# A change to a kernel

A Trainium2 kernel in Tile for eight cores. Each change is traced through the code before it is run; then its result is given, and at the end why.

## The inputs

From the reference program:

~~~python
kernel_name = 'mk_hybrid_d1_jaxref_r8_379b2b'
~~~

The reference program's inputs, by name, type and shape, before any split over the cores:

~~~text
L0_attn_a_x: bfloat16 [4, 512, 128]
L0_attn_a_Wq: bfloat16 [128, 128]
L0_attn_a_Wk: bfloat16 [128, 128]
L0_attn_a_Wv: bfloat16 [128, 128]
L0_attn_a_Wo: bfloat16 [128, 128]
L0_attn_a_bo: bfloat16 [128]
L0_attn_b_A: bfloat16 [256, 16]
L0_attn_b_Bm: bfloat16 [256, 16]
L0_attn_b_Cm: bfloat16 [16, 256]
L0_attn_b_Dv: bfloat16 [256]
L0_attn_b_W_dt: bfloat16 [256, 1]
L0_attn_b_conv_w: bfloat16 [256, 1, 3]
L0_attn_b_W_in: bfloat16 [512, 128]
L0_attn_b_W_out: bfloat16 [128, 256]
L0_ffn_Wg: bfloat16 [8, 128]
L0_ffn_bg: bfloat16 [8]
L0_ffn_bias: bfloat16 [8]
L0_ffn_W1: bfloat16 [8, 512, 128]
L0_ffn_b1: bfloat16 [8, 512]
L0_ffn_W2: bfloat16 [8, 128, 512]
L0_ffn_b2: bfloat16 [8, 128]
L0_ffn_Ws1: bfloat16 [512, 128]
L0_ffn_bs1: bfloat16 [512]
L0_ffn_Ws2: bfloat16 [128, 512]
L0_ffn_bs2: bfloat16 [128]
~~~

## The kernel

This version passes the check below. Parts that the changes do not touch are left out, as marked.

~~~python
import ml_dtypes
import numpy as np
from concourse import bass, mybir
from concourse.kernels.custom_comms.operand import DstId, remote_transfer
from concourse.libnrt import (
    PhysicalAddress,
    get_dma_mask_from_physical,
    logical_to_physical_core_id,
)
BF = mybir.dt.bfloat16
F32 = mybir.dt.float32
AF = mybir.ActivationFunctionType
OP = mybir.AluOpType
AX = mybir.AxisListType
EPS = 1e-5
THR = 1.0
K_ID, K_NEG, K_HM, K_DM, K_N = 0, 128, 256, 272, 288
C_I0, C_I1, C_COS1, C_SIN1, C_N1 = 0, 128, 256, 768, 1280
D_COS2, D_SIN2, D_SOB, D_SPA, D_SOA, D_SPB, D_SIG, D_N2 = 0, 384, 768, 770, 772, 774, 776, 784
SLOTS = ((3, 1), (0, 1), (2, 0), (3, 2), (1, 0))
def input_shard_spec():
    return {"L0_attn_a_x": (("core_a", "core_b"), None, None)}
# ... lines 23 to 36 left out
        def table(fn, slots):
            pos = np.concatenate([SLOTS[i][s] * 128 + np.arange(128, dtype=np.float32) for i in slots])
            return fn(pos[None, :] * inv[(np.arange(128) % 8) // 2][:, None])
# ... lines 40 to 55 left out
def send_arms(tc):
    for arm in tc.SwitchCoreId([mybir.EngineType.Pool], n=512):
        rank = arm.logical % 8
        base = arm.logical - rank
        def to(r, base=base, arm=arm):
            dst = logical_to_physical_core_id(base + r, arm.node_id_4, trn_type="TRN2")
            pa = PhysicalAddress.from_phys(dst)
            src = logical_to_physical_core_id(arm.logical, arm.node_id_4, trn_type="TRN2")
            mask = get_dma_mask_from_physical(src, dst)
            return DstId(rid=pa.rid, pnc=pa.pnc), [1 << b for b in range(16) if mask >> b & 1]
        yield rank, to
def kernel(tc, ins, outs):
# ... lines 68 to 70 left out
    P = lambda n: ins["L0_attn_a_" + n]
    S = lambda n: ins["L0_attn_b_" + n]
# ... lines 73 to 77 left out
    ydr = nc.dram_tensor("ydr", [4, 512, 128], BF)
    V, A, G, T, SP = nc.vector, nc.scalar, nc.gpsimd, nc.tensor, nc.sync
# ... lines 80 to 90 left out
    ):
        cnt = [0]
        def big():
            cnt[0] += 1
            return pbig.tile([128, 1024], F32, name=f"big{cnt[0]}", tag="big")
        turn, held = [0, 0], [False]
        def sm(j, dt=F32):
            cnt[0] += 1
            skip(j)
            k = 1 if held[0] and j == 0 else turn[j]
            return ((psa0, psa1), (psb0, psb1))[j][k].tile(
                [128, 512 if dt == F32 else 1024], dt, name=f"s{cnt[0]}", tag=f"s{j}{k}"
            )
        def skip(j):
            turn[j] = 1 - turn[j]
        def W(shape, dt, name):
            return wp.tile(shape, dt, name=name)
        def mm(o, l, r, st=True, sp=True):
            return T.matmul(o, lhsT=l, rhs=r, start=st, stop=sp, skip_group_check=True)
# ... lines 110 to 115 left out
        W2T = W([128, 4, 9, 128], BF, "W2T")
        WinT = W([128, 512], BF, "WinT")
        w0 = W([128, 9, 512], BF, "w0")
        WoutT = W([128, 2, 128], BF, "WoutT")
# ... lines 120 to 130 left out
        for a in range(3):
# ... lines 132 to 134 left out
            )
        SP.dma_start_transpose(out=WinT[:].unsqueeze(1), in_=S("W_in")[:, :])
        SP.dma_start_transpose(out=WoutT[:], in_=S("W_out")[:, :])
        SP.dma_start_transpose(out=CmT[:], in_=S("Cm")[:, :])
# ... lines 139 to 144 left out
        A.dma_start(out=c1[:], in_=kc1[bass.ds(s_ * 128, 128), :])
        A.preload_act_table(AF.Exp)
        A.dma_start(out=c2[:], in_=kc2[bass.ds(s_ * 128, 128), :])
        G.dma_start(out=kc[:], in_=kc0[:, :])
        boB = W([128, 128], BF, "boB")
        G.dma_start(out=boB[:], in_=P("bo")[:].partition_broadcast(128))
        Wgn = W([8, 128], BF, "Wgn")
        G.dma_start(out=Wgn[:], in_=Fi("Wg")[:, :])
        gb = W([8, 2], BF, "gb")
        G.dma_start(out=gb[:, 0:1], in_=Fi("bg")[:].unsqueeze(1))
        G.dma_start(out=gb[:, 1:2], in_=Fi("bias")[:].unsqueeze(1))
# ... lines 156 to 158 left out
        V.memset(wz[:], 0.0)
        warm = sm(1)
        def keep_warm(n, to=None):
            for _ in range(n):
                mm((to or warm)[:, 0:512], wz[:, 0:128], wz[:])
        keep_warm(9)
        b2z = W([128, 128], BF, "b2z")
        V.memset(b2z[:], 0.0)
# ... lines 167 to 170 left out
        QA = W([128, 16, 256], BF, "QA")
        QB = W([128, 16, 128], BF, "QB")
        KL = W([128, 256], BF, "KL")
        KH = W([128, 2, 256], BF, "KH")
# ... lines 175 to 178 left out
        A.copy(out=QA[0:64, 8:16, :], in_=wz[0:64, 0:256].unsqueeze(1).to_broadcast([64, 8, 256]))
        gram = sm(1)
        for i in range(2):
            mm(gram[:, i * 128 : (i + 1) * 128], wT[:, i, :], wT[:, i, :])
        gsq = W([128, 256], BF, "gsq")
        A.activation(out=gsq[:], in_=gram[:, 0:256], func=AF.Square)
        A.copy(out=QB[0:64, 8:16, :], in_=wz[0:64, 0:128].unsqueeze(1).to_broadcast([64, 8, 128]))
        ST = {}
        def stats_tile(e, tag, nb):
            st = ST[tag] = W([128, nb, 9], F32, f"st{tag}")
            e.memset(st[:], 0.0)
            e.memset(st[:, :, 8:9], 128 * EPS)
        for tag in ("a0", "a1"):
            stats_tile(V, tag, 2)
        def stats(src, nb, tag, between=None):
            st = ST[tag]
            mv = tp.tile([128, nb, 2], F32, name=f"mv{tag}", tag=f"mv{nb}")
            rs = tp.tile([128, nb], F32, name=f"rs{tag}", tag=f"rs{nb}")
            for j in range(nb):
                V.bn_stats(out=st[:, j, 0:6], in_=src[:, j, :])
            if between:
                between()
            for j in range(nb):
                V.bn_aggr(out=mv[:, j, :], in_=st[:, j, :])
            G.tensor_tensor(out=rs[:], in0=mv[:, :, 1], in1=mhalf[:, 0:nb], op=OP.pow)
            return mv, rs
        def normed(dst, src, mv, rs, j):
            return V.tensor_scalar(
                out=dst, in0=src, scalar1=mv[:, j, 0:1], scalar2=rs[:, j : j + 1], op0=OP.subtract, op1=OP.mult
            )
        ident = kc[:, K_ID : K_ID + 128]
        lo = stats(xb[:, 0:2, :], 2, "a0")
        hi = stats(xb[:, 2:4, :], 2, "a1")
        HM = W([128, 16, 128], BF, "HM")
        G.tensor_copy(out=HM[:], in_=kc[:, K_HM : K_HM + 16].unsqueeze(2).to_broadcast([128, 16, 128]))
        AB = W([128, 2, 2, 16], BF, "AB")
        G.dma_start(out=AB[:, 0], in_=S("A")[:, :].rearrange("(a p) n -> p a n", p=128))
        G.dma_start(out=AB[:, 1], in_=S("Bm")[:, :].rearrange("(a p) n -> p a n", p=128))
        Wdt = W([128, 2, 2], BF, "Wdt")
        G.dma_start(out=Wdt[:, 0, :], in_=S("W_dt")[:, :].rearrange("(a p) o -> p (a o)", p=128))
        xh = W([128, 4, 128], BF, "xh")
        def norm_in(*blocks):
            for b in blocks:
                normed(xh[:, b, :], xb[:, b, :], *(lo, hi)[b // 2], b % 2)
# ... lines 223 to 225 left out
        V.tensor_scalar(out=wR[:, :, :, 0], in0=wv[:, :, :, 1], scalar1=-1.0, scalar2=None, op0=OP.mult)
        V.tensor_copy(out=wR[:, :, :, 1], in_=wv[:, :, :, 0])
        norm_in(3, 2)
        wq, wk = wT[:, 0, :], wT[:, 1, :]
        wqr, wkr = (wR[:, i].rearrange("p i t -> p (i t)") for i in range(2))
        sg = W([128, 2], F32, "sg")
        V.tensor_copy(out=sg[:], in_=c2[:, D_SIG : D_SIG + 2])
        for i in range(2):
            V.tensor_copy(out=Va[:, 3 + i, :, 8:9], in_=sg[:, i : i + 1].unsqueeze(1).to_broadcast([128, 16, 1]))
        Fq = sm(1)
        for i in range(2):
            mm(Fq[:, i * 16 : (i + 1) * 16], gsq[:, i * 128 : (i + 1) * 128], kc[:, K_HM : K_HM + 16], i == 0, True)
# ... lines 238 to 243 left out
        xs1 = big()
        xs2 = sm(0)
        for i in (1, 0, 2, 3, 4):
            o = xs1[:, i * 128 : (i + 1) * 128] if i < 3 else xs2[:, (i - 3) * 128 : (i - 2) * 128]
# ... lines 248 to 253 left out
        )
        Ft = sm(1)
        mm(Ft[0:1, 0:32], ones[:], Fm[:].rearrange("p i h -> p (i h)"))
        xT1 = W([128, 384], BF, "xT1")
        xT2 = W([128, 256], BF, "xT2")
        A.copy(out=xT1[:], in_=xs1[:, 0:384])
        V.tensor_copy(out=xT2[:], in_=xs2[:, 0:256])
        V.tensor_copy(out=Fs[:], in_=Ft[0:1, 0:32])
# ... lines 262 to 264 left out
        V.tensor_scalar(out=ok[:], in0=ok[:], scalar1=THR, scalar2=None, op0=OP.is_le)
        V.tensor_reduce(out=safe[:], in_=ok[:], axis=AX.X, op=OP.min)
        qk1 = W([128, 512], BF, "qk1")
        q2 = W([128, 128], BF, "q2")
        pr1, pm1, pq2 = sm(1), big(), big()
        for pp, a, b in ((pr1, wqr, wkr), (pm1, wq, wk)):
            mm(pp[:, 0:256], a, xT1[:, 0:256])
            mm(pp[:, 256:512], b, xT1[:, 128:384])
        for o, a, b in ((0, wqr, wkr), (512, wq, wk)):
            mm(pq2[:, o : o + 128], a, xT2[:, 0:128])
            mm(pq2[:, o + 128 : o + 384], b, xT2[:, 0:256])
        vp = sm(0)
        for i, xv in enumerate((xT1[:, 128:256], xT1[:, 256:384], xT2[:, 0:128], xT2[:, 128:256])):
            mm(vp[:, i * 128 : (i + 1) * 128], xv, wT[:, 2, :])
# ... lines 279 to 281 left out
        A.copy(out=r1[0][:], in_=pr1[:])
        V.tensor_tensor(out=r1[1][:], in0=pm1[:, 0:512], in1=c1[:, C_COS1 : C_COS1 + 512], op=OP.mult)
# ... lines 284 to 287 left out
        V.tensor_tensor(out=r1[2][:], in0=r1[0][:], in1=c1[:, C_SIN1 : C_SIN1 + 512], op=OP.mult)
        V.tensor_tensor(out=qk1[:], in0=r1[1][:], in1=r1[2][:], op=OP.add)
        A.copy(out=r2[0][:], in_=pq2[:, 0:384])
        A.copy(out=r2[1][:], in_=pq2[:, 512:896])
        G.tensor_copy(out=KH[:, 0, :], in_=qk1[:, 256:512])
        G.dma_start(out=Wdt[:, 1, :], in_=S("Dv")[:].rearrange("(a p) -> p a", p=128))
        cwB = W([128, 256, 3], BF, "cwB")
        G.dma_start(
            out=cwB[:].rearrange("p e k -> p (e k)"),
            in_=S("conv_w")[:, :, :].rearrange("e o k -> (e o k)").partition_broadcast(128),
        )
        DvB = W([128, 256], BF, "DvB")
        G.dma_start(out=DvB[:], in_=S("Dv")[:].partition_broadcast(128))
        Winn = W([128, 2, 128], BF, "Winn")
        G.dma_start(out=Winn[:], in_=S("W_in")[256:512, :].rearrange("(a p) d -> p a d", p=128))
        def rope2():
            V.tensor_tensor(out=r2[2][:], in0=r2[0][:], in1=c2[:, D_SIN2 : D_SIN2 + 384], op=OP.mult)
            V.tensor_tensor(out=r2[3][:], in0=r2[1][:], in1=c2[:, D_COS2 : D_COS2 + 384], op=OP.mult)
            V.tensor_tensor(out=q2[:], in0=r2[2][:, 0:128], in1=r2[3][:, 0:128], op=OP.add)
            V.tensor_tensor(out=KL[0:64, :], in0=r2[2][0:64, 128:384], in1=r2[3][0:64, 128:384], op=OP.add)
            V.tensor_tensor(out=KH[64:128, 1, :], in0=r2[2][64:128, 128:384], in1=r2[3][64:128, 128:384], op=OP.add)
        def half(h0):
            return slice(0, 64) if h0 < 8 else slice(64, 128)
        def maskA(h0, n):
            r = half(h0)
            V.tensor_tensor(
                out=QA[r, h0 : h0 + n, :].rearrange("p h (b c) -> p h b c", b=2),
                in0=qk1[r, 0:256].rearrange("p (b c) -> p b c", b=2).unsqueeze(1).to_broadcast([64, n, 2, 128]),
                in1=HM[r, h0 : h0 + n, :].unsqueeze(2).to_broadcast([64, n, 2, 128]),
                op=OP.mult,
            )
        def maskB(h0, n):
            r = half(h0)
            V.tensor_tensor(
                out=QB[r, h0 : h0 + n, :], in0=q2[r, :].unsqueeze(1).to_broadcast([64, n, 128]),
                in1=HM[r, h0 : h0 + n, :], op=OP.mult,
            )
# ... lines 325 to 330 left out
        def softexp(sp, name):
            pT = pp_.tile([128, 8, 128], BF, name=name, tag="pT")
            n = 8 // len(sp)
            for i, t in enumerate(sp):
                A.activation(
                    out=pT[:, i * n : (i + 1) * n, :].rearrange("p u c -> p (u c)"), in_=t[:], func=AF.Exp, scale=0.125
                )
            return pT
        def score_tiles(i):
            return [sm(1), sm(1)] if i % 3 == 2 else [big()]
        def unit(sp, u):
            n = 8 // len(sp)
            return sp[u // n][:, u % n * 128 : (u % n + 1) * 128]
        def scoresA(g, mid):
            sp = score_tiles(g)
            for i in range(4):
                if i == 2:
                    mid()
                h = 4 * g + i
                kk = keys[h // 8]
                mm(unit(sp, 2 * i), kk[K_A], QA[:, h, 128:256], True, False)
                mm(unit(sp, 2 * i), ident, neg, False, True)
                mm(unit(sp, 2 * i + 1), kk[K_O2], QA[:, h, 0:128])
            return sp
        def valuesA(g, pT):
            for i in range(4):
                h = 4 * g + i
                mm(oA[:, :, h, :], pT[:, 2 * i + 1, :], Va[:, 3:5, h, :], g == 0 and i == 0, False)
                mm(oA[:, 0, h, :], pT[:, 2 * i, :], Va[:, 0, h, :], False, True)
        keysB = (K_A, K_B, K_O1)
        def scoresB(g, mid):
            sp = score_tiles(4 + g)
            for i in range(8):
                if i == 4:
                    mid()
                h, k = divmod(8 * g + i, 3)
                mm(unit(sp, i), keys[h // 8][keysB[k]], QB[:, h, :], True, k != 1)
                if k == 1:
                    mm(unit(sp, i), ident, neg, False, True)
            return sp
        def valuesB(g, pT):
            for i in range(8):
                h, k = divmod(8 * g + i, 3)
                mm(oB[:, h, :], pT[:, i, :], Va[:, k, h, :], False, k == 2)
# ... lines 375 to 379 left out
        def gate_weights():
            V.tensor_copy(out=gc[:], in_=Wgn[:, 0:1])
            V.tensor_scalar(out=Wg2[:], in0=Wgn[:], scalar1=gc[:], scalar2=None, op0=OP.subtract)
            V.tensor_tensor(out=Wg2[:, 0:1], in0=gb[:, 0:1], in1=gb[:, 1:2], op=OP.add)
        def gate_weights_T():
            pt = sm(0, BF)
            T.transpose(out=pt[:, 0:8], in_=Wg2[:], identity=ident[0:8, 0:8])
            V.tensor_copy(out=WgT[:], in_=pt[:, 0:8])
        A.copy(out=Va[:, 0, :, 0:8], in_=vh(0))
        for i in range(2):
            A.activation(out=Va[:, 3 + i, :, 0:8], in_=vh(1), func=AF.Copy, scale=sg[:, i : i + 1])
        A.copy(out=Va[:, 1:3, :, 0:8], in_=vp[:, 256:512].rearrange("p (b h d) -> p b h d", b=2, h=16))
        def true_max():
            MA = W([128, 256], BF, "MA")
            MB = W([128, 512], BF, "MB")
# ... lines 395 to 398 left out
            maskB(8, 8)
            pt = sm(1, BF)
            T.transpose(out=pt[:, 0:128], in_=neg, identity=ident)
            V.memset(MB[:], 0.0)
            V.tensor_copy(out=MA[:, 0:128], in_=pt[:, 0:128])
            V.tensor_copy(out=MB[:, 256:384], in_=pt[:, 0:128])
            for o, c in ((MA, 1), (MB, 0)):
                V.tensor_scalar(
                    out=o[:, 128:256], in0=sg[:, c : c + 1].to_broadcast([128, 128]), scalar1=-80000.0, scalar2=None,
                    op0=OP.mult,
                )
# ... lines 410 to 419 left out
            for g in range(8):
# ... lines 421 to 428 left out
                )
            V.tensor_scalar(out=mx[:, 2, :], in0=mx[:, 0, :], scalar1=sg[:, 0:1], scalar2=None, op0=OP.mult)
            V.scalar_tensor_tensor(
                out=mx[:, 2, :], in0=mx[:, 1, :], scalar=sg[:, 1:2], in1=mx[:, 2, :], op0=OP.mult, op1=OP.add
            )
            MT = W([128, 3, 128], BF, "MT")
            V.memset(MT[:], 0.0)
            for c, h in ((64, 0), (0, 8)):
                V.tensor_scalar(out=MT[:, :, c : c + 8], in0=mx[:, :, h : h + 8], scalar1=-1.0, scalar2=None, op0=OP.mult)
                V.scalar_tensor_tensor(
                    out=MT[:, :, c + 8 : c + 16], in0=mx[:, :, h : h + 8], scalar=-1.0, in1=MT[:, :, c : c + 8],
                    op0=OP.mult, op1=OP.subtract,
                )
            pt = sm(1, BF)
            for i in range(3):
                T.transpose(out=pt[:, i * 128 : (i + 1) * 128], in_=MT[:, i, :], identity=ident)
# ... lines 445 to 467 left out
        ov = psa0.tile([128, 512], F32, name="ov", tag="s00")
# ... lines 469 to 475 left out
        def frames():
            tags = ("f00", "f01", "s0", "s1", "f10", "f11")
            st = W([128, 6, 9], F32, "stn")
            G.memset(st[:], 0.0)
            G.memset(st[:, :, 8:9], 128 * EPS)
            for i, tag in enumerate(tags):
                ST[tag] = st[:, i : i + 1, :]
            for f in range(2):
                for j in range(2):
                    G.memset(xt[f][j][:, 0:1], 1.0)
                    G.memset(wr[f][j][:], 0.0)
                    G.memset(wr[f][j][:, 8:9], 1.0)
        def post_attn(j):
            rec = tp.tile([128, 16, 1], F32, name=f"rec{j}", tag="rec")
            at = tp.tile([128, 128], BF, name=f"at{j}", tag="at")
            if j == 0:
                o = oA[:, 0]
            else:
                tot = W([128, 16, 9], F32, "tot")
                V.tensor_tensor(out=tot[:], in0=oB, in1=obs[:], op=OP.add)
                o = tot[:]
            V.reciprocal(out=rec[:], in_=o[:, :, 8:9])
            V.tensor_tensor(
                out=at[:].rearrange("p (h d) -> p h d", h=16), in0=o[:, :, 0:8], in1=rec[:].to_broadcast([128, 16, 8]),
                op=OP.mult,
            )
            if j == 0:
                V.tensor_copy(out=obs[:], in_=oA[:, 1])
            yield
            pt = sm(j, BF)
            T.transpose(out=pt[:, 0:128], in_=at[:], identity=ident)
            atT = tp.tile([128, 128], BF, name=f"atT{j}", tag="atT")
            V.tensor_copy(out=atT[:], in_=pt[:, 0:128])
            yield
            po = sm(j)
            b0, b1 = SLOTS[3 if j else 1]
            mm(po[:, 0:128], c1[:, C_I0 : C_I0 + 128], xb[:, b0, :], True, False)
            mm(po[:, 0:128], c1[:, C_I1 : C_I1 + 128], xb[:, b1, :], False, False)
            mm(po[:, 0:128], atT[:], wT[:, 3, :], False, True)
            V.tensor_tensor(out=x1[:, j, :], in0=po[:, 0:128], in1=boB[:], op=OP.add)
        class FFN:
            def __init__(self, f, j, xin, xout):
                self.f, self.j, self.xin, self.xout = f, j, xin, xout
                self.tag = f"{f}{j}"
                self.hs, self.hb, self.po = {}, {}, {}
                self.side = []
            def norm(self):
                f, j = self.f, self.j
                mv, rs = stats(self.xin[:, j : j + 1, :], 1, "f" + self.tag)
                yield
                normed(xt[f][j][:, 1:128], self.xin[:, j, 1:128], mv, rs, 0)
                yield
                pt = sm(j, BF)
                T.transpose(out=pt[:, 0:128], in_=xt[f][j][:], identity=ident)
                self.xT = W([128, 128], BF, f"xT{self.tag}")
                V.tensor_copy(out=self.xT[:], in_=pt[:, 0:128])
            def logits(self):
                j = self.j
                lg = sm(j)
                mm(lg[:, 0:8], self.xT[:], WgT[:])
                self.ls = tp.tile([128, 8], F32, name=f"ls{self.tag}", tag="ls")
                self.m8 = tp.tile([128, 8], F32, name=f"m8{self.tag}", tag="m8")
                V.tensor_copy(out=self.ls[:], in_=lg[:, 0:8])
                V.max(out=self.m8[:], in_=self.ls[:])
            def gates_a(self):
                self.th = th = tp.tile([128, 8], F32, name=f"th{self.tag}", tag="th")
                A.activation(out=th[:], in_=self.ls[:], func=AF.Tanh, scale=0.5)
            def gates_parts(self):
                f, j, th = self.f, self.j, self.th
                self.wf = W([128, 8], F32, f"wf{self.tag}")
                self.sum = W([128, 128], F32, f"acc{self.tag}")
                V.tensor_scalar(out=th[:], in0=th[:], scalar1=0.5, scalar2=0.5, op0=OP.mult, op1=OP.add)
                yield
                V.scalar_tensor_tensor(
                    out=self.wf[:], in0=self.ls[:], scalar=self.m8[:, 1:2], in1=th[:], op0=OP.is_ge, op1=OP.mult
                )
                yield
                V.tensor_copy(out=wr[f][j][:, 0:8], in_=self.wf[:])
            def gates(self):
                for _ in self.gates_parts():
                    pass
            def gates_T(self):
                f, j = self.f, self.j
                pw = sm(1 - j, BF)
                T.transpose(out=pw[:, 0:128], in_=wr[f][j][:], identity=ident)
                self.wrT = W([128, 128], BF, f"wrT{self.tag}")
                V.tensor_copy(out=self.wrT[:], in_=pw[:, 0:128])
            def up(self, g):
                self.up_mm(g)
                self.up_act(g)
            def up_mm(self, g, lo=0, hi=8):
                hb = self.hb[g] = big()
                for i, (e, t) in enumerate(groups[g]):
                    if lo <= i < hi:
                        mm(hb[:, i * 128 : (i + 1) * 128], W1p[:, e, t * 128 : (t + 1) * 128], self.xT[:])
            def up_act(self, g, lo=0, hi=8):
                hi, hb = min(hi, len(groups[g])), self.hb[g]
                if lo == 0:
                    self.ht = hp.tile([128, 8, 128], BF, name=f"h{self.tag}{g}", tag="h")
                ht = self.ht
                A.activation(
                    out=ht[:, lo:hi, :].rearrange("p i c -> p (i c)"), in_=hb[:, lo * 128 : hi * 128], func=AF.Gelu
                )
                for i in range(lo, hi):
                    self.hs[groups[g][i]] = ht[:, i, :]
            def mm(self, g, swap=False, apart=False, only=None):
                if g not in self.po:
                    po = sm(self.j ^ swap)
                    self.po[g] = [po[:, 0:128], (big() if apart else po)[:, 128:256]]
                es = [e for e, t in groups[g] if t == 3]
                for i, e in enumerate(es):
                    for t in range(4) if only in (None, i) else ():
                        mm(self.po[g][i], self.hs[e, t], W2T[:, t, e, :], t == 0 and (apart or not i), t == 3 and e != 8)
            def last(self):
                po = self.po[4][0]
                mm(po, self.wrT[:], b2z[:], False, not self.side)
                for s in self.side:
                    mm(po, ident, s[:], False, s is self.side[-1])
            def acc_side(self, g, only=None):
                po = self.po[g]
                for i, e in enumerate([e for e, t in groups[g] if t == 3]):
                    if only not in (None, i):
                        continue
                    s = W([128, 128], BF, f"sd{self.tag}{e}")
                    A.activation(
                        out=s[:], in_=po[i], func=AF.Copy, scale=self.wf[:, e : e + 1]
                    )
                    self.side.append(s)
            def acc(self, g, only=None):
                j, po = self.j, self.po[g]
                for i, e in enumerate([e for e, t in groups[g] if t == 3]):
                    if only not in (None, i):
                        continue
                    o, w = po[i], self.wf[:, e : e + 1] if e < 8 else None
                    if e == 8:
                        V.tensor_tensor(out=self.xout[:, j, :], in0=o, in1=self.sum[:], op=OP.add)
                    elif e == 1 and j == 0:
                        self.odd = W([128, 128], F32, f"odd{self.tag}")
                        V.tensor_scalar(out=self.odd[:], in0=o, scalar1=w, scalar2=None, op0=OP.mult)
                    else:
                        s = self.odd if e % 2 and j == 0 else self.sum
                        V.scalar_tensor_tensor(
                            out=s[:], in0=o, scalar=w, in1=s[:] if e else self.xin[:, j, :], op0=OP.mult, op1=OP.add
                        )
            def fold(self):
                V.tensor_tensor(out=self.sum[:], in0=self.sum[:], in1=self.odd[:], op=OP.add)
        x2 = W([128, 2, 128], F32, "x2")
        x3 = W([128, 2, 128], F32, "x3")
        x4 = W([128, 2, 128], BF, "x4")
        f1 = [FFN(0, j, x1, x2) for j in range(2)]
        f2 = [FFN(1, j, x3, x4) for j in range(2)]
        def weights1():
            for a in range(9):
                V.tensor_tensor(out=W1p[:, a, :], in0=W1T[:, a, :], in1=w0[:, a, :], op=OP.subtract)
                if a in (1, 4, 6, 7):
                    b = {1: 0, 4: 2, 6: 5, 7: 7}[a]
                    G.dma_start(
                        out=W1p[0:1, b : a + 1, :].rearrange("p e h -> p (e h)"),
                        in_=Fi("b1")[b : a + 1, :].rearrange("e h -> (e h)").unsqueeze(0),
                    )
                elif a == 8:
                    G.dma_start(out=W1p[0:1, 8, :], in_=Fi("bs1")[:].unsqueeze(0))
                yield
        def chain(*gens):
            for g in gens:
                if callable(g):
                    g()
                    yield
                else:
                    yield from g
                    yield
        Wc = W([128, 4, 256], BF, "Wc")
        WoH = W([128, 2, 128], BF, "WoH")
        wm = W([128, 1], F32, "wm")
        Wa = W([128, 128], BF, "Wa")
        Wgm = W([128, 128], BF, "Wgm")
        M1 = W([128, 128], BF, "M1")
        CmO = W([96, 128], BF, "CmO")
        CmR = W([128, 2, 96], BF, "CmR")
        zt = W([128, 2, 128], BF, "zt")
        zT = W([128, 2, 130], BF, "zT")
        stt = W([96, 2, 128], F32, "stt")
        mt = [W([96, 128], BF, f"mt{j}") for j in range(2)]
        EDG = [W([128, 128], BF, f"edg{j}") for j in range(2)]
        SPt = [W([96, 4], F32, f"spt{j}") for j in range(2)]
        su = [W([96, 128], F32, f"su{j}") for j in range(2)]
        ini = W([96, 2], F32, "ini")
        car = W([96, 1], F32, "car")
        wmR = W([128, 128], BF, "wmR")
        def weights2():
            WdR = W([128, 2, 128], BF, "WdR")
            WdB = W([128, 2, 16], BF, "WdB")
            DvW = W([128, 2, 128], BF, "DvW")
            G.tensor_copy(out=WdR[:], in_=Wdt[:, 0, :].unsqueeze(2).to_broadcast([128, 2, 128]))
            G.tensor_tensor(
                out=WdB[:], in0=AB[:, 1, :, :], in1=Wdt[:, 0, :].unsqueeze(2).to_broadcast([128, 2, 16]), op=OP.mult
            )
            yield
            G.tensor_tensor(
                out=DvW[:], in0=Winn[:], in1=Wdt[:, 1, :].unsqueeze(2).to_broadcast([128, 2, 128]), op=OP.mult
            )
            G.memset(Wa[:], 0.0)
            G.memset(Wgm[:], 0.0)
            G.memset(CmR[:], 0.0)
            G.tensor_copy(
                out=CmR[:].rearrange("p a (k n) -> p a k n", k=3)[:, :, :, 0:16],
                in_=CmT[:].unsqueeze(2).to_broadcast([128, 2, 3, 16]),
            )
            G.memset(zT[:], 0.0)
            yield
            V.tensor_reduce(out=wm[:], in_=WinT[:, 256:512], axis=AX.X, op=OP.add)
            V.tensor_scalar(out=wm[:], in0=wm[:], scalar1=1.0 / 256, scalar2=None, op0=OP.mult)
            yield
            pw = sm(0)
            for a in range(2):
                mm(pw[:, 0:16], WdR[:, a, :], AB[:, 0, a, :], a == 0, a == 1)
            for a in range(2):
                mm(pw[:, 16:32], Winn[:, a, :], WdB[:, a, :], False, a == 1)
            for a in range(2):
                mm(pw[:, 128:256], DvW[:, a, :], WoutT[:, a, :], False, a == 1)
            for a in range(2):
                mm(pw[0:96, 256:384], CmR[:, a, :], WoutT[:, a, :], False, a == 1)
            yield
            V.tensor_copy(out=Wgm[:, 0:16], in_=pw[:, 16:32])
            V.tensor_scalar(
                out=Wa[:, 0:96].rearrange("p (k n) -> p k n", k=3)[:, :, 0:16],
                in0=pw[:, 0:16].unsqueeze(1).to_broadcast([128, 3, 16]), scalar1=wm[:], scalar2=None, op0=OP.mult,
            )
            yield
            A.copy(out=M1[:], in_=pw[:, 128:256])
            A.copy(out=CmO[:], in_=pw[0:96, 256:384])
            yield
            for j in range(2):
                G.memset(EDG[j][:], 0.0)
                G.memset(SPt[j][:], 0.0)
                G.memset(su[j][:], 0.0)
            G.memset(SPt[0][0:16, 1:2], 1.0)
            G.memset(SPt[1][0:64, 0:1], 1.0)
            G.memset(car[:], 1.0)
            G.memset(ini[:], 0.0)
            for r in (32, 64):
                G.memset(ini[r : r + 16, 1:2], 1.0)
                G.tensor_copy(out=ini[r : r + 16, 0:1], in_=sg[r : r + 16, 0:1])
            G.tensor_copy(out=wmR[:], in_=wm[:].to_broadcast([128, 128]))
            for k in range(3):
                G.tensor_tensor(out=Wc[:, k, :], in0=WinT[:, 0:256], in1=cwB[:, :, k], op=OP.mult)
            G.tensor_tensor(out=Wc[:, 3, :], in0=WinT[:, 256:512], in1=DvB[:], op=OP.mult)
            G.tensor_tensor(out=Wc[:, 1, :], in0=Wc[:, 1, :], in1=Wc[:, 3, :], op=OP.subtract)
            for r in (32, 64):
                G.tensor_copy(out=CmZ[r : r + 16, 0, :], in_=CmZ[0:16, 0, :])
            G.tensor_scalar(out=CmZ[:, 1, :], in0=CmZ[:, 0, :], scalar1=-1.0, scalar2=None, op0=OP.mult)
            G.tensor_scalar(out=WoH[:], in0=WoutT[:], scalar1=0.5, scalar2=None, op0=OP.mult)
        steps = [("A", g) for g in range(4)] + [("B", g) for g in range(6)]
        scores = lambda t, mid: (scoresA if t[0] == "A" else scoresB)(t[1], mid)
        side = chain(post_attn(0), f1[0].norm())
        wgen = weights1()
        def late_loads():
            yield
            yield
            G.dma_start(out=b2z[0:8, :], in_=Fi("b2")[:, :])
            G.dma_start(out=b2z[8:9, :], in_=Fi("bs2")[:].unsqueeze(0))
            G.dma_start(out=CmZ[0:16, 0, :], in_=S("Cm")[:, :])
        lw = late_loads()
        w2 = weights2()
        vals = lambda t, p: (valuesA if t[0] == "A" else valuesB)(t[1], p)
        prev = None
        for i, (blk, g) in enumerate(steps):
            if i == 0:
                sps.append(scores(steps[1], no))
            pT = softexp(sps[i], f"pT{i}")
            def mid():
                if i == 4:
                    gate_weights_T()
                if i in (5, 6):
                    next(side)
            if prev:
                vals(*prev)
            if i == 4:
                next(side)
            if i + 2 < len(steps):
                sps.append(scores(steps[i + 2], mid))
            if i == 1:
                frames()
            if i == 3:
                gate_weights()
            prev = ((blk, g), pT)
            if i == 6:
                next(side)
            for _ in range({3: 2, 4: 2, 5: 1, 6: 2}.get(i, 0)):
                next(wgen, None)
            next(lw, None)
            if i in (2, 4):
                next(w2, None)
            if i == 8:
                keep_warm(4, sm(0))
            if i == 9:
                for _ in side:
                    pass
                a_ = f1[0]
        held[0] = False
        A.preload_act_table(AF.Gelu)
        vals(*prev)
        a_.up(0)
        for _ in wgen:
            pass
        zc = [zT[:, j, 1:129] for j in range(2)]
        def ssm_pre(j, ap=None, between=None):
            mv, rs = stats(x2[:, j : j + 1, :], 1, f"s{j}", between)
            yield
            normed(zt[:, j, :], x2[:, j, :], mv, rs, 0)
            yield
            pt = sm(j, BF)
            T.transpose(out=pt[:, 0:128], in_=zt[:, j, :], identity=ident)
            V.tensor_copy(out=zc[j], in_=pt[:, 0:128])
            yield
            ap = (ap or sm)(j)
            mm(ap[:, 0:128], Wa[:], zc[j])
            mm(ap[:, 128:256], wmR[:], zc[j])
            mm(ap[:, 256:384], Wgm[:], zc[j])
            dts = tp.tile([16, 128], F32, name=f"dts{j}", tag="dts")
            A.copy(out=dts[:], in_=ap[0:16, 128:256])
            yield
            V.tensor_tensor(out=su[j][0:16, :], in0=ap[0:16, 256:384], in1=dts[:], op=OP.mult)
            yield
            V.tensor_tensor_scan(
                out=stt[:, j, :], data0=ap[0:96, 0:128], data1=su[j][:], initial=ini[:, j : j + 1], op0=OP.mult, op1=OP.add
            )
        def exchange(cc, j):
            for rank, to in send_arms(tc):
                d, e = to(rank ^ 1)
                me, f = to(rank)
                par = rank & 1
                sem = cc.sems[j].sem
                tr = [
                    remote_transfer(dst_ids=[d], dma_engine_mask=e[i], remote_sem=sem, src=src, dst=dst)
                    for i, (src, dst) in enumerate(
                        [(zt[0:1, j, :], EDG[j][0:1, :]), (zt[127:128, j, :], EDG[j][1:2, :])]
                    )
                ]
                so = 2 * par if j == 0 else 1 - par
                for i, t in enumerate((d, me)[: 2 - j]):
                    m = [q for q in (e, f)[i] if q > e[1]][4 * i : 4 * i + 4]
                    for k, r in enumerate((32, 0)):
                        c = so + k * (1 - j)
                        o = 64 if j and k else 32
                        tr.append(
                            remote_transfer(
                                dst_ids=[t], dma_engine_mask=sum(m[2 * k : 2 * k + 2]), remote_sem=sem,
                                src=stt[r : r + 16, j, 127:128], dst=SPt[j][o : o + 16, c : c + 1],
                            )
                        )
                cc.remote_dma_fused(tr)
            cc.wait_inc(cc.sems[j], 10 - 4 * j, acquire=[EDG[j][:], SPt[j][:]])
        def carries():
            V.tensor_scalar(out=mt[0][:], in0=stt[:, 0, :], scalar1=SPt[0][:, 1:2], scalar2=None, op0=OP.mult)
            yield
            c = [SPt[0][32:48, k : k + 1] for k in range(4)]
            V.scalar_tensor_tensor(out=car[32:48, :], in0=c[1], scalar=c[2], in1=c[3], op0=OP.mult, op1=OP.add)
            yield
            V.tensor_scalar(
                out=mt[1][:], in0=stt[:, 1, :], scalar1=car[:], scalar2=SPt[1][:, 0:1], op0=OP.mult, op1=OP.mult
            )
        def ssm_main(j, D):
            y = sm(0)[:, 0:256]
            for e in range(2):
                es = slice(e * 128, (e + 1) * 128)
                mm(y[:, es], Wc[:, 3, es], zc[j], e == 0, False)
                mm(D[:, es], Wc[:, 0, es], zT[:, j, 0:128], e == 0, False)
                mm(D[:, es], Wc[:, 1, es], zc[j], False, False)
                mm(D[:, es], Wc[:, 2, es], zT[:, j, 2:130], False, False)
            return y
        def ssm_states(j, k, t):
            for e in range(2):
                es = slice(e * 128, (e + 1) * 128)
                mm(t[:, es], CmZ[:, k, es], mt[j][:], False, not k)
        def ssm_post(j, y, D):
            po = sm(j)
            hp_, o = po[:, 128:130], po[:, 0:128]
            def halos():
                so, sp_ = (D_SOB, D_SPA) if j == 0 else (D_SOA, D_SPB)
                mm(hp_, zt[:, 1 - j, :], c2[:, so : so + 2], False, False)
                mm(hp_, EDG[j][:], c2[:, sp_ : sp_ + 2], False, True)
            def copy():
                hl = tp.tile([128, 2], BF, name=f"hl{j}", tag="hl")
                V.tensor_copy(out=hl[:], in_=hp_)
                return hl
            mm(o, zc[j], ident, True, False)
            mm(o, zc[j], M1[:], False, False)
            if j:
                yield
                halos()
                hl = copy()
            ssm_states(j, 0, y)
            th = tp.tile([128, 256], F32, name=f"tg{j}", tag="tg")
            A.activation(out=th[:], in_=y, func=AF.Tanh, scale=0.5)
            t = tp.tile([128, 256], BF, name=f"tz{j}", tag="tz")
            if j:
                yield
            ssm_states(j, 1, D)
            yield
            if not j:
                mm(o, mt[0][:], CmO[:], False, False)
                halos()
                hl = copy()
                yield
            for e in range(2):
                es = slice(e * 128, (e + 1) * 128)
                mm(D[:, e * 128 : e * 128 + 1], Wc[:, 0, es], hl[:, 0:1], False, False)
                mm(D[:, e * 128 + 127 : e * 128 + 128], Wc[:, 2, es], hl[:, 1:2], False, e == 1)
            V.scalar_tensor_tensor(out=t[:], in0=th[:], scalar=1.0, in1=D, op0=OP.add, op1=OP.mult)
            yield
            if j:
                mm(o, mt[1][:], CmO[:], False, False)
            yield
            for e in range(2):
                mm(o, t[:, e * 128 : (e + 1) * 128], WoH[:, e, :], False, e == 1)
            V.tensor_tensor(out=x3[:, j, :], in0=o, in1=x2[:, j, :], op=OP.add)
        def run(gen):
            for _ in gen:
                pass
        SP.dma_start(
            out=ydr[:, :, :].rearrange("b (p c) d -> p b (c d)", p=128),
            in_=W1p[:, 8, :].unsqueeze(1).to_broadcast([128, 4, 512]),
        )
        a_, b_ = f1
        side = chain(post_attn(1), f1[1].norm())
        next(side)
        next(w2)
        a_.up(1)
        a_.logits()
        a_.gates_a()
        next(w2)
        next(side)
        next(w2)
        next(side)
        next(w2)
        next(side)
        a_.gates()
        a_.up(2)
        a_.up(3)
        a_.mm(0)
        a_.mm(1)
        a_.up(4)
        next(side)
        a_.acc(0, 0)
        next(side)
        a_.acc(0, 1)
        a_.mm(2, True)
        a_.acc(1)
        b_.up(0)
        b_.logits()
        a_.acc(2)
        b_.up_mm(1)
        b_.gates_a()
        b_.up_act(1)
        skip(1)
        a_.gates_T()
        a_.mm(3)
        a_.mm(4)
        a_.last()
        b_.up(2)
        bg = b_.gates_parts()
        a_.acc(3)
        next(bg)
        a_.fold()
        next(bg)
        a_.acc(4)
        run(bg)
        run(w2)
        shared = [EDG[0][:], EDG[1][:], SPt[0][:], SPt[1][:], ydr[:, :, :]]
        with tc.collective(replica_groups=[list(range(8))], shared_outs=shared, sems=4) as cc:
            wide = []
            def wide_ap(j):
                wide.append(big())
                return wide[0]
            side = ssm_pre(0, wide_ap)
            next(side)
            b_.up(3)
            b_.mm(0)
            b_.acc(0)
            b_.up(4)
            b_.mm(1)
            b_.acc_side(1)
            next(side)
            b_.gates_T()
            b_.mm(2, True)
            b_.acc_side(2)
            b_.mm(3, apart=True, only=0)
            next(side)
            b_.mm(3, only=1)
            b_.acc(3)
            b_.mm(4)
            next(side)
            b_.last()
            next(side)
            b_.acc(4)
            run(side)
            exchange(cc, 0)
            sB = ssm_pre(1)
            next(sB)
            wb = big()
            DA = wb[:, 512:768]
            yA = ssm_main(0, DA)
            keep_warm(5, wb)
            cg = carries()
            next(cg)
            post = ssm_post(0, yA, DA)
            next(post)
            next(sB)
            next(cg)
            next(post)
            next(sB)
            next(post)
            next(sB)
            next(post)
            next(sB)
            run(post)
            n0 = f2[0].norm()
            next(n0)
            run(sB)
            exchange(cc, 1)
            next(n0)
            a_, b_ = f2
            DB = sm(1)[:, 0:256]
            yB = ssm_main(1, DB)
            keep_warm(3, big())
            post = ssm_post(1, yB, DB)
            next(post)
            run(cg)
            run(n0)
            next(post)
            a_.up_mm(0)
            next(post)
            def send(j):
                for rank, to in send_arms(tc):
                    d, e = to(0)
                    b, s = divmod(rank, 2)
                    blk = 3 - s if j else s
                    cc.remote_dma_fused(
                        [
                            remote_transfer(
                                dst_ids=[d], dma_engine_mask=sum(e[:8]), remote_sem=cc.sems[2 + j].sem,
                                src=x4[:, j, :], dst=ydr[b, blk * 128 : blk * 128 + 128, :],
                            )
                        ]
                    )
                    if rank == 0:
                        cc.wait_inc(cc.sems[2 + j], 64, acquire=[ydr[:, :, :]])
                SP.dma_start(out=out[:, j * 256 : j * 256 + 256, :], in_=ydr[:, j * 256 : j * 256 + 256, :])
            next(post)
            a_.up_act(0)
            a_.up(1)
            next(post)
            run(post)
            a_.logits()
            n1 = b_.norm()
            next(n1)
            a_.gates_a()
            a_.up(2)
            a_.gates()
            a_.mm(0)
            a_.up(3)
            next(n1)
            a_.mm(1)
            run(n1)
            a_.up(4)
            a_.mm(2, True, only=0)
            b_.up(0)
            a_.mm(2, only=1)
            a_.acc(0)
            a_.acc(1)
            b_.logits()
            b_.up_mm(1)
            b_.up_act(1)
            b_.gates_a()
            a_.mm(3)
            a_.acc(2)
            skip(1)
            a_.gates_T()
            b_.up(2)
            a_.mm(4)
            a_.last()
            bg = b_.gates_parts()
            a_.acc(3)
            next(bg)
            a_.fold()
            next(bg)
            a_.acc(4)
            send(0)
            run(bg)
            b_.up(3)
            b_.mm(0)
            b_.acc(0)
            b_.up(4)
            b_.gates_T()
            b_.mm(1)
            b_.acc_side(1)
            b_.mm(2, True)
            b_.acc_side(2)
            b_.mm(3, apart=True)
            b_.acc(3)
            b_.mm(4, True)
            b_.last()
            b_.acc(4)
            send(1)
~~~

## The check

Each version is built for the chip and then run in the instruction-level simulator with its race detector on. The run must end, and the outputs must be finite and agree with the reference within bounds. A version can fail by a data race, a semaphore race, a deadlock, NaN or inf, wrong values, a read of memory that it has not written, or a refusal by the build. The simulator fills memory that was never written with NaN and refuses most reads of bytes that still belong to an earlier tile. Tile gives a tile its slot at its first write; tiles of one tag take their slots in the order in which the code first writes them, while other ready work may be reordered; a deadlock over slots is found when the kernel is built. The race detector takes semaphore waits and drains, with what follows from them, as order. Queue order serves between TensorE's matmuls and transposes, except in the row-tile case below; on another engine it does not order a compute instruction's write after an earlier compute instruction's read, whatever the distance. It also counts as data races, when nothing orders them, two engines on one PSUM bank and 32-partition quadrant, reads included; two matmuls from different row tiles of one tiling mode into one bank and quadrant; and two Pool instructions in which different Q7 cores both read or both write the same 16 partitions, the cores being counted from each operand's start partition. A wait on an engine's compute instruction covers its earlier compute instructions. Most reads of SBUF or PSUM bytes last written under another tensor's name are refused, padding included.

## Change 1, to the kernel above

~~~diff
--- before.py
+++ after.py
@@ -683,28 +683,6 @@
             )
             G.memset(zT[:], 0.0)
             yield
-            V.tensor_reduce(out=wm[:], in_=WinT[:, 256:512], axis=AX.X, op=OP.add)
-            V.tensor_scalar(out=wm[:], in0=wm[:], scalar1=1.0 / 256, scalar2=None, op0=OP.mult)
-            yield
-            pw = sm(0)
-            for a in range(2):
-                mm(pw[:, 0:16], WdR[:, a, :], AB[:, 0, a, :], a == 0, a == 1)
-            for a in range(2):
-                mm(pw[:, 16:32], Winn[:, a, :], WdB[:, a, :], False, a == 1)
-            for a in range(2):
-                mm(pw[:, 128:256], DvW[:, a, :], WoutT[:, a, :], False, a == 1)
-            for a in range(2):
-                mm(pw[0:96, 256:384], CmR[:, a, :], WoutT[:, a, :], False, a == 1)
-            yield
-            V.tensor_copy(out=Wgm[:, 0:16], in_=pw[:, 16:32])
-            V.tensor_scalar(
-                out=Wa[:, 0:96].rearrange("p (k n) -> p k n", k=3)[:, :, 0:16],
-                in0=pw[:, 0:16].unsqueeze(1).to_broadcast([128, 3, 16]), scalar1=wm[:], scalar2=None, op0=OP.mult,
-            )
-            yield
-            A.copy(out=M1[:], in_=pw[:, 128:256])
-            A.copy(out=CmO[:], in_=pw[0:96, 256:384])
-            yield
             for j in range(2):
                 G.memset(EDG[j][:], 0.0)
                 G.memset(SPt[j][:], 0.0)
@@ -716,15 +694,41 @@
             for r in (32, 64):
                 G.memset(ini[r : r + 16, 1:2], 1.0)
                 G.tensor_copy(out=ini[r : r + 16, 0:1], in_=sg[r : r + 16, 0:1])
+            yield
+            V.tensor_reduce(out=wm[:], in_=WinT[:, 256:512], axis=AX.X, op=OP.add)
+            V.tensor_scalar(out=wm[:], in0=wm[:], scalar1=1.0 / 256, scalar2=None, op0=OP.mult)
+            yield
+            pw = sm(0)
+            for a in range(2):
+                mm(pw[:, 0:16], WdR[:, a, :], AB[:, 0, a, :], a == 0, a == 1)
+            for a in range(2):
+                mm(pw[:, 16:32], Winn[:, a, :], WdB[:, a, :], False, a == 1)
+            for a in range(2):
+                mm(pw[:, 128:256], DvW[:, a, :], WoutT[:, a, :], False, a == 1)
+            for a in range(2):
+                mm(pw[0:96, 256:384], CmR[:, a, :], WoutT[:, a, :], False, a == 1)
+            yield
+            V.tensor_copy(out=Wgm[:, 0:16], in_=pw[:, 16:32])
+            V.tensor_scalar(
+                out=Wa[:, 0:96].rearrange("p (k n) -> p k n", k=3)[:, :, 0:16],
+                in0=pw[:, 0:16].unsqueeze(1).to_broadcast([128, 3, 16]), scalar1=wm[:], scalar2=None, op0=OP.mult,
+            )
+            yield
+            A.copy(out=M1[:], in_=pw[:, 128:256])
+            A.copy(out=CmO[:], in_=pw[0:96, 256:384])
+            yield
             G.tensor_copy(out=wmR[:], in_=wm[:].to_broadcast([128, 128]))
-            for k in range(3):
-                G.tensor_tensor(out=Wc[:, k, :], in0=WinT[:, 0:256], in1=cwB[:, :, k], op=OP.mult)
-            G.tensor_tensor(out=Wc[:, 3, :], in0=WinT[:, 256:512], in1=DvB[:], op=OP.mult)
-            G.tensor_tensor(out=Wc[:, 1, :], in0=Wc[:, 1, :], in1=Wc[:, 3, :], op=OP.subtract)
             for r in (32, 64):
                 G.tensor_copy(out=CmZ[r : r + 16, 0, :], in_=CmZ[0:16, 0, :])
             G.tensor_scalar(out=CmZ[:, 1, :], in0=CmZ[:, 0, :], scalar1=-1.0, scalar2=None, op0=OP.mult)
             G.tensor_scalar(out=WoH[:], in0=WoutT[:], scalar1=0.5, scalar2=None, op0=OP.mult)
+        def weights3():
+            for k in range(3):
+                G.tensor_tensor(out=Wc[:, k, :], in0=WinT[:, 0:256], in1=cwB[:, :, k], op=OP.mult)
+            yield
+            G.tensor_tensor(out=Wc[:, 3, :], in0=WinT[:, 256:512], in1=DvB[:], op=OP.mult)
+            G.tensor_tensor(out=Wc[:, 1, :], in0=Wc[:, 1, :], in1=Wc[:, 3, :], op=OP.subtract)
+        w3 = weights3()
         steps = [("A", g) for g in range(4)] + [("B", g) for g in range(6)]
         scores = lambda t, mid: (scoresA if t[0] == "A" else scoresB)(t[1], mid)
         side = chain(post_attn(0), f1[0].norm())
@@ -767,7 +771,8 @@
             if i in (2, 4):
                 next(w2, None)
             if i == 8:
-                keep_warm(4, sm(0))
+                keep_warm(3, sm(0))
+                next(w2)
             if i == 9:
                 for _ in side:
                     pass
@@ -776,8 +781,6 @@
         A.preload_act_table(AF.Gelu)
         vals(*prev)
         a_.up(0)
-        for _ in wgen:
-            pass
         zc = [zT[:, j, 1:129] for j in range(2)]
         def ssm_pre(j, ap=None, between=None):
             mv, rs = stats(x2[:, j : j + 1, :], 1, f"s{j}", between)
@@ -893,16 +896,19 @@
         def run(gen):
             for _ in gen:
                 pass
+        a_, b_ = f1
+        side = chain(post_attn(1), f1[1].norm())
+        next(side)
+        for _ in wgen:
+            pass
+        next(w2)
+        next(w3)
+        a_.up(1)
+        a_.logits()
         SP.dma_start(
             out=ydr[:, :, :].rearrange("b (p c) d -> p b (c d)", p=128),
             in_=W1p[:, 8, :].unsqueeze(1).to_broadcast([128, 4, 512]),
         )
-        a_, b_ = f1
-        side = chain(post_attn(1), f1[1].norm())
-        next(side)
-        next(w2)
-        a_.up(1)
-        a_.logits()
         a_.gates_a()
         next(w2)
         next(side)
@@ -941,6 +947,7 @@
         next(bg)
         a_.acc(4)
         run(bg)
+        run(w3)
         run(w2)
         shared = [EDG[0][:], EDG[1][:], SPt[0][:], SPt[1][:], ydr[:, :, :]]
         with tc.collective(replica_groups=[list(range(8))], shared_outs=shared, sems=4) as cc:
~~~

### Trace

1. Hunks in order.
 - `weights2`: the memset block (EDG, SPt, su, car, ini, and the `sg` copies) moves ahead of the `wm` segment and gets its own `yield`. The `Wc` work moves out.
 - New `weights3`: three `Wc[:, k, :]` products, a yield, then the `Wc` row 3 product and the subtract.
 - i == 8: `keep_warm(3, sm(0))` replaces 4, and `next(w2)` is added.
 - After `a_.up(0)`: the `wgen` drain leaves.
 - After `next(side)`: `wgen` drain, `next(w2)`, `next(w3)`, `up(1)`, `logits`, then the moved ydr DMA.
 - Tail: `run(w3)` before `run(w2)`.

2. Does the generator count still line up? The segments of `w2` are now: 1 WdR/WdB, 2 DvW to `zT`, 3 memsets, 4 `wm`, 5 `pw`, 6 Wgm/Wa, 7 M1/CmO, 8 the rest. Calls at i = 2 and 4 run 1 and 2, and i = 8 runs 3. The four later `next(w2)` calls run 4 to 7, and `run(w2)` runs 8. Formerly the same four ran `wm`, `pw`, Wgm/Wa and M1/CmO. Each therefore stands at its old call, and no call meets StopIteration.

3. Does any PSUM turn shift? `pw = sm(0)` is still taken at the call after `a_.gates_a()`. The `sm(0)` at i = 8 is still one call. `logits` takes `sm(0)` as before, and the first `next(side)` runs `post_attn(1)` to its first yield with no `sm`. So `turn` has the same sequence, and so does tag "big": `up(0)`, then `up(1)`. Three warm matmuls instead of four write a tile nobody reads; the first has start=True.

4. `wgen`: trips at i = 3, 4, 5, 6 are 2 + 2 + 1 + 2 = 7, so a = 0..6 are done inside the loop and a = 7, 8 remain. Could a reader now precede them? `a_.up(0)` already preceded the drain. `groups` is left out; `acc(0, 0)`, `acc(0, 1)` and the `e == 8` use of `po[4][0]` fit experts 0, 1 in group 0 and 8 in group 4. `up(1)` and everything later come after the drain in program order. The bias row DMAs for rows 7 and 8 are issued in that drain too.

5. The ydr DMA reads `W1p[:, 8, :]`. Who wrote it? The subtract for a = 8 and the DMA into `W1p[0:1, 8, :]`, both in the drain, which is traced earlier. No later line writes W1p. Shape: 512 x 128 / 128 = 512 elements per partition and block, matching `[128, 4, 512]`. It remains ahead of `tc.collective`, which lists ydr in `shared`, so the initial fill stays before any remote write by traced dependency.

6. Segment 3 at i = 8: are the sources ready? Constants, and `sg`, which VectorE wrote before the attention loop. Destinations EDG, SPt, su, car and ini are created before `weights2` and have no earlier reader or writer printed. `su[j][0:16]`, the scans, `carries` and the exchange come much later. Writing sooner removes nothing they wait on.

7. Pool cores: `G.memset(ini[:], 0.0)` gives partitions 32-47 to core 2, while `ini[32:48, 1:2]` starts at 32 and is counted as core 0. Is that write unordered? The bytes overlap, so this is a WAW pair in tile access history, for which Tile generates the semaphores. The Trainium skill's GPSIMD page says consecutive Pool instructions are no barrier, so the wait is what matters; the order of these lines is untouched by the move. What of read-read pairs, which need no data dependency? `sg[32:48]` and `sg[64:80]` are each read by Pool once. In segment 8 both CmZ copies read `CmZ[0:16, 0, :]` from start 0, core 0, and the `tensor_scalar` reads 0-15 on core 0 too. No mismatch within `sg` or within `CmZ`; pairs across tensors are not compared here.

8. `weights3` operands: WinT, cwB, DvB and Wc are SBUF, all starting at partition 0, so legal for Pool and the same cores throughout. WinT and cwB are loaded earlier. The subtract reads `Wc[:, 1, :]` from the first segment and row 3 just before it. `next(w3)` then `run(w3)` covers both halves, before `ssm_main` reads Wc inside the collective.

9. `wmR` reads `wm` in segment 8, after segment 4 wrote it. `CmZ` row 0 is loaded by `late_loads` on its third `next`, at i = 2. CmZ's initial fill is in left-out lines, untouched here.

10. Slots and stalls: no tile is added, and `WdR`, `WdB`, `DvW` are created in segment 1 as before. Pool work at i = 8 waits on nothing later, and the `Wc` products wait only on early loads, so Pool cannot block a producer cyclically.

11. Forecast: no fault found. The riskiest new access is the moved ydr fill from `W1p[:, 8, :]`; `for _ in wgen: pass`, now ahead of it, closes it. A pass is expected.

Verdict before the run: it passes the check (chance of passing: 90 in 100).

### Result

The version passed the check.

## Why change 1 passed

A near version read memory that it had not written, or went out of bounds:

~~~text
concourse.bass_interp.WorkerFailure: Worker process crashed during simulation: 1 (exit code 1), 2 (exit code 1), 3 (exit code 1), 4 (exit code 1), 5 (exit code 1), 6 (exit code 1), 7 (exit code 1), 8 (exit code 1)
Worker 1 raised RuntimeError: Attempt to read data for sbuf tensor W1p_483 (id: 70) accessed memory that's uninitialized
(The other workers' errors are in this exception's `raised`, and on stderr.)
~~~

From that version to this one:

~~~diff
--- before.py
+++ after.py
@@ -897,8 +897,4 @@
             for _ in gen:
                 pass
-        SP.dma_start(
-            out=ydr[:, :, :].rearrange("b (p c) d -> p b (c d)", p=128),
-            in_=W1p[:, 8, :].unsqueeze(1).to_broadcast([128, 4, 512]),
-        )
         a_, b_ = f1
         side = chain(post_attn(1), f1[1].norm())
@@ -910,4 +906,8 @@
         a_.up(1)
         a_.logits()
+        SP.dma_start(
+            out=ydr[:, :, :].rearrange("b (p c) d -> p b (c d)", p=128),
+            in_=W1p[:, 8, :].unsqueeze(1).to_broadcast([128, 4, 512]),
+        )
         a_.gates_a()
         next(w2)
~~~

The version holds because the fill of `ydr`, which reads `W1p[:, 8, :]`, stands after the drain `for _ in wgen: pass`. The loop calls `next(wgen, None)` 2 + 2 + 1 + 2 = 7 times, so on leaving it only rows 0 to 6 of W1p are written. Rows 7 and 8 and their bias rows are written only by the drain.

In the kernel before the change the drain stood straight after `a_.up(0)`, ahead of the fill. The change moves the drain behind `next(side)`, so a fill left in its old place would be traced before anything writes row 8.

The near version does just that: its `SP.dma_start` comes before `a_, b_ = f1`. The message names W1p and uninitialized memory. It does not print the instruction, but the differing lines leave that read of row 8 as the only candidate, since the passing version differs only in where the fill stands.

The deciding rule is how Tile orders work: it takes dependencies from traced accesses, so a read traced before its write has no producer to wait for. Here the fill follows the drain, so it waits for the subtract of a = 8 and the DMA into `W1p[0:1, 8, :]`. It still precedes `tc.collective`, which lists `ydr` in `shared`.

The trace in hindsight. The forecast was right. Steps 4 and 5 decided it: seven trips leave a = 7 and 8 to the drain, and the moved fill comes after that drain. The near version confirms this as the sensitive point. Step 4 rested partly on the left-out `groups` when it placed experts 0 and 1 in group 0 and expert 8 in group 4. Step 9 left the initial fill of CmZ to unprinted lines. The passing check settles, for this checker, the Pool core pairs of step 7 (in the simulator) and the slots of step 10 (at the build); no chip run is shown.

To carry over. When the drain of a generator that writes weights is moved later, count how many trips have already run, and check that every reader of the remaining rows, a bulk fill by DMA included, is traced after the new place.
